# A change to a kernel

A Trainium2 kernel in raw Bass. Each change is traced through the code before it is run; then its result is given, and at the end why.

## The inputs

From the reference program:

~~~python
kernel_name = 'mk_hybrid_d1_jaxref_r8_982b76'
~~~

The reference program's inputs, by name, type and shape:

~~~text
L0_attn_a_x: float32 [4, 512, 128]
L0_attn_a_Wq: float32 [128, 128]
L0_attn_a_bq: float32 [128]
L0_attn_a_Wk: float32 [128, 128]
L0_attn_a_bk: float32 [128]
L0_attn_a_Wv: float32 [128, 128]
L0_attn_a_bv: float32 [128]
L0_attn_a_Wo: float32 [128, 128]
L0_attn_a_bo: float32 [128]
L0_attn_b_norm_g: float32 [128]
L0_attn_b_norm_b: float32 [128]
L0_attn_b_Wconcept: float32 [128, 128]
L0_attn_b_bconcept: float32 [128]
L0_attn_b_Wcg: float32 [128, 128]
L0_attn_b_bcg: float32 [128]
L0_attn_b_Wfg: float32 [64, 128]
L0_attn_b_bfg: float32 [64]
L0_attn_b_Wtg: float32 [1, 128]
L0_attn_b_btg: float32 [1]
L0_attn_b_Wband: float32 [4, 128]
L0_attn_b_bband: float32 [4]
L0_attn_b_Wsp: float32 [128, 128]
L0_attn_b_freq_importance: float32 [64]
L0_attn_b_log_decay: float32 [64]
L0_attn_b_frequencies: float32 [64]
L0_attn_b_dt: float32 [64]
L0_attn_b_Wgate: float32 [128, 128]
L0_attn_b_bgate: float32 [128]
L0_attn_b_Wfs: float32 [128, 128]
L0_attn_b_output_scale: float32 [1]
L0_attn_b_norm2_g: float32 [128]
L0_attn_b_norm2_b: float32 [128]
L0_attn_b_W1: float32 [512, 128]
L0_attn_b_b1: float32 [512]
L0_attn_b_W2: float32 [128, 512]
L0_attn_b_b2: float32 [128]
L0_ffn_W1: float32 [8, 512, 128]
L0_ffn_W2: float32 [8, 128, 512]
L0_ffn_Wr: float32 [8, 128]
~~~

## The kernel

This version passes the check below. Parts that the changes do not touch are left out, as marked.

~~~python
import math
from contextlib import ExitStack
import concourse.bass as bass
import numpy as np
from concourse import mybir
ALU = mybir.AluOpType
ACT = mybir.ActivationFunctionType
AX = mybir.AxisListType
F32 = mybir.dt.float32
BF16 = mybir.dt.bfloat16
I32 = mybir.dt.int32
U32 = mybir.dt.uint32
P = 128
B, S, D = 4, 512, 128
NT = B * S // P
TPB = S // P
EPS = 1e-5
ROUND = 12582912.0
NE, DFF = 8, 512
FT = DFF // P
NSLOT = (2 * NT * P + NE * (P - 1)) // P
GT = TPB
NG = NT // GT
# ... lines 24 to 26 left out
FIRST = (0, full_tiles(NG - 2), full_tiles(NG - 1), NSLOT)
STAGES = len(STAGE_GROUPS)
REGION = B * S + P
MW_PIECES = 4
ROW = D + 1
class Carver:
    def __init__(self, whole):
        self.whole, self.at = whole, 0
    def take(self, n):
        self.at += n
        return self.whole[:, self.at - n:self.at]
    def make(self, shape, dt=F32):
        a = self.take(math.prod(shape[1:])).bitcast(dt)
        if len(shape) == 3:
            return a.rearrange("p (a b) -> p a b", a=shape[1])
        if len(shape) == 4:
            return a.rearrange("p (a b c) -> p a b c", a=shape[1], b=shape[2])
        return a
class Chain:
    def __init__(self, engine, semaphore, base=0):
        self.engine, self.semaphore, self.count, self.base = engine, semaphore, 0, base
    def did(self, instruction):
        instruction.then_inc(self.semaphore, 1)
        self.count += 1
        return instruction
    def settle(self):
        self.engine.wait_ge(self.semaphore, self.base + self.count)
    def link(self, instruction):
        self.did(instruction)
        self.settle()
# ... lines 57 to 61 left out
    def sem(name):
        made.append(nc.alloc_semaphore(f"{tag}_{name}"))
        return made[-1]
# ... lines 65 to 74 left out
def over_slot_tiles(engine, step, steps=NSLOT + 3, begin=0):
# ... lines 76 to 80 left out
    for i in range(LOOPED, steps):
        step(i, i % 4)
class Router:
    def __init__(self, nc, ctx, c, mw, pads, xs_dram, s_weights):
        def sb(name, shape, dt=F32):
            return ctx.enter_context(nc.sbuf_tensor(f"r_{name}", shape, dt))
        self.c, self.mw, self.pad_rows, self.xs_dram, self.s_weights = c, mw, pads, xs_dram, s_weights
        self.stats = sb("stats", [P, NT, 6])
# ... lines 89 to 94 stand in the diff
        self.rest = sb("rest", [P, NT, NE])
        self.work = sb("work", [P, NT, NE])
        self.first = sb("first", [P, NT])
        self.oh = sb("oh", [P, 2, NT, NE])
        self.top = sb("top", [P, 2, NT])
        self.chosen = sb("chosen", [P, NT, NE], BF16)
        self.before = sb("before", [P, NT + 1, NE], BF16)
# ... lines 102 to 105 left out
        self.tiles = sb("tiles", [1, NE])
# ... lines 107 to 121 left out
    def begin(self, sem, x, bank_t, bank_r, bank_n):
        self.x, self.bank_t = x, bank_t
        self.logit_sums = lambda g: bank_r(g)[:, 0:GT * NE]
        self.rank_sums = lambda g: bank_r(g)[:, GT * NE:2 * GT * NE]
# ... lines 126 to 132 stand in the diff
        self.s_t = sem("router_T_psum")
        self.s_tc = sem("router_T_copied")
        self.s_lg = sem("logits")
        self.s_ch = sem("chosen")
        self.s_rank = sem("ranks")
        self.s_total = sem("totals")
# ... lines 139 to 141 left out
        self.s_slot = sem("slots")
        self.s_off = sem("expert_offsets")
# ... lines 144 to 146 left out
        self.chain = None
    def start(self, dve):
        self.chain = Chain(dve, self.s_chain)
# ... lines 150 to 195 stand in the diff
    def slots(self, dve, g):
        ch, ts = self.chain, slice(g * GT, (g + 1) * GT)
        dve.wait_ge(self.s_rank, g + 1)
        ch.link(dve.tensor_tensor(self.pos[:, ts, :], self.rank_sums(g).rearrange("p (t e) -> p t e", e=NE),
                                  bc(self.c["region"][:, :], GT, 1), ALU.add))
        for k in range(2):
            ch.did(dve.tensor_tensor(self.mine[:, ts, k, :], self.oh[:, k, ts, :], self.pos[:, ts, :], ALU.mult))
        ch.settle()
        ch.link(dve.tensor_reduce(self.slot[:, ts, :], self.mine[:, ts, :, :], AX.X, ALU.add))
        dve.tensor_copy(self.sloti[:, ts, :], self.slot[:, ts, :]).then_inc(self.s_slot, 1)
    def plan(self, dve, s):
        ch, c, tiles, taken = self.chain, self.c, self.tiles, self.taken
        at, last = slice(FIRST[s], FIRST[s + 1]), s == STAGES - 1
# ... lines 209 to 227 left out
        dve.tensor_scalar(self.eoff[:, at], eid, float(NE - 1), float(DFF), ALU.min, ALU.mult).then_inc(self.s_off, 1)
        ch.link(dve.tensor_reduce(first_tile, passed_tiles, AX.X, ALU.add))
        ch.link(dve.scalar_tensor_tensor(first_tile, place, taken[:, 0:1], first_tile, ALU.add, ALU.subtract))
        dve.wait_ge(self.s_off, 2 * s + 1)
        ch.link(dve.tensor_scalar(eid, eid, float(REGION), None, ALU.mult))
        dve.scalar_tensor_tensor(self.roff[:, at], first_tile, float(P), eid, ALU.mult, ALU.add).then_inc(self.s_off, 1)
# ... lines 234 to 238 left out
    def gates(self, dve):
        ch, gap, gate = self.chain, self.gap, self.gate
        dve.tensor_tensor(gap[:, :], self.top[:, 1, :], self.top[:, 0, :], ALU.subtract).then_inc(self.s_gap, 1)
        dve.wait_ge(self.s_egap, 1)
        ch.link(dve.tensor_scalar(gap[:, :], self.egap[:, :], 1.0, None, ALU.add))
        ch.link(dve.reciprocal(gate[:, 0, :], gap[:, :]))
# ... lines 245 to 253 stand in the diff
    def copy_T(self, act, g):
        act.wait_ge(self.s_t, g + 1)
        if g:
            act.wait_ge(self.s_lg, g)
        act.activation(self.xnT[:, :], self.bank_t(g), ACT.Copy).then_inc(self.s_tc, 1)
    def copy_rows(self, act, g):
        act.wait_ge(self.s_xn, (g + 1) * GT)
        act.activation(self.rows[:, 1, g * GT:(g + 1) * GT, 0:D], self.rows[:, 0, g * GT:(g + 1) * GT, 0:D],
                       ACT.Copy).then_inc(self.s_copy, 1)
    def gap_exponentials(self, act):
        act.wait_ge(self.s_gap, 1)
        act.activation(self.egap[:, :], self.gap[:, :], ACT.Exp).then_inc(self.s_egap, 1)
    def transposes(self, pe, g):
        pe.wait_ge(self.s_xn, GT * g + GT)
        if g:
            pe.wait_ge(self.s_tc, g)
        for t in range(GT):
            mm = pe.transpose(self.bank_t(g)[:, t * P:(t + 1) * P], self.rows[:, 0, GT * g + t, 0:D],
                              self.c["ident"][:, :])
        mm.then_inc(self.s_t, 1)
    def logits(self, pe, g):
        pe.wait_ge(self.s_weights, 16)
        pe.wait_ge(self.s_tc, g + 1)
        if g:
            pe.wait_ge(self.s_slot, g)
        for t in range(GT):
            mm = pe.matmul(self.logit_sums(g)[:, t * NE:(t + 1) * NE], self.xnT[:, t * P:(t + 1) * P],
                           self.mw["wr"][:, :], start=True, stop=True)
        mm.then_inc(self.s_lg, 1)
    def ranks(self, pe, g):
# ... lines 284 to 289 left out
    def totals(self, pe, s):
# ... lines 291 to 312 left out
    def scatter(self, pool, g, k, tiles=range(GT)):
# ... lines 314 to 322 left out
class Experts:
# ... lines 324 to 326 left out
        self.ps, self.x, self.c, self.mw, self.router = ps, x, c, mw, router
# ... lines 328 to 446 left out
    def scale_first(self, act):
        for t in range(NT):
            act.wait_ge(self.s_res[0][t // GT], 16)
            act.activation(self.ytok[:, 0, t, :], self.ytok[:, 0, t, :], ACT.Copy,
                           scale=self.router.gate[:, 0, t:t + 1]).then_inc(self.s_gated, 1)
# ... lines 452 to 470 left out
        sem = phase_semaphores(nc, ctx, "moe1")
# ... lines 472 to 496 left out
NH, DH = 16, 8
HG = 4
UNITS = B * NH // HG
GROUPS = NH // HG
# ... lines 501 to 506 left out
def attention(nc, ps, x, x_rows, c, consts, att, parts_dram, router, turns, experts, store, load_moe_weights, load_ssm_weights):
    with ExitStack() as ctx:
        def sb(name, shape, dt=F32):
            return ctx.enter_context(nc.sbuf_tensor(f"at_{name}", shape, dt))
        sem = phase_semaphores(nc, ctx, "at")
        w = {k: sb(f"w_{k}", list(v.shape)) for k, v in att.items()}
        hats = sb("hats", [P, 2, SLOTS, HG, S], BF16)
        hatq, hatk = hats[:, 0, :, :, :], hats[:, 1, :, :, :]
        vall = sb("vall", [P, NT, D])
        pt = store[:, 0:20 * S].rearrange("p (a k n) -> p a k n", a=2, k=5)
        vext = sb("vext", [P, TPB, NH, 32])
        mx = sb("mx", [P, 2, TPB, HG])
        mh = sb("mh", [P, TPB, 2, HG], BF16)
        mT = sb("mT", [2 * HG, S], BF16)
        oT = w["rotary"]
        rden = sb("rden", [P, NH])
        on = sb("on", [P, TPB, D])
        onT = w["wqk"]
        stats = sb("stats", [P, NT, 6])
        mv = sb("mv", [P, NT, 2])
        std = sb("std", [P, NT])
        rstd = sb("rstd", [P, NT])
        free = Carver(store)
        carve = free.take
        xn = carve(2 * TPB * D).rearrange("p (a t d) -> p a t d", a=2, d=D)
        xnT = carve(2 * S).rearrange("p (a t) -> p a t", a=2)
        rot = carve(4 * S).rearrange("p (k m t) -> p k m t", k=2, m=2)
        full = carve(4 * S).rearrange("p (a k t) -> p a k t", a=2, k=2)
        rest = carve(2 * S).rearrange("p (k t) -> p k t", k=2)
        part = carve(6 * S).bitcast(BF16).rearrange("p (a k i t) -> p a k i t", a=2, k=2, i=3)
# ... lines 537 to 541 left out
        s_mv, s_std, s_xn, s_t, s_xc = sem("moments"), sem("std"), sem("xn"), sem("xnT_psum"), sem("xnT_copied")
        s_pr, s_rot, s_v = sem("projected"), sem("rotated"), sem("values")
        s_full, s_p0, s_r1, s_p1, s_p2 = (sem(f"split{k}") for k in range(5))
        s_store = [sem(f"parts_stored{b}") for b in range(B)]
        s_hat = [sem(f"hat{i}") for i in range(SLOTS)]
        s_a, s_ar, s_b, s_e = sem("a_psum"), sem("a_max"), sem("b_psum"), sem("b_exp")
# ... lines 548 to 554 stand in the diff
        tail_bank = lambda b, r: ps[:, 4 + r % 2, :] if b == B - 1 else bankM
        router_bank = lambda g: bankM if g < NG - 2 else bankA(1)
        router.begin(sem, x, router_bank, router_bank, lambda s: router_bank(STAGE_GROUPS[s] - 1))
        turns.begin(sem)
        turns.later(sem)
        idle = Carver(router.rows[:, :, :, :].rearrange("p k t o -> p (k t o)"))
# ... lines 561 to 566 left out
        experts.begin(sem, {k: home.get(k, early).make(shape, dt) for k, (shape, dt) in Experts.SHAPES.items()}, staged=True)
        WQKV = ("wqk", "qk_bias", "wv", "rotary", "bv")
# ... lines 569 to 571 left out
        B_CHUNKS = [[(h, 0, 0, 0), (h, 1, 1, 0), (h, 3, 1, 384)] for h in range(4)] \
            + [[(h, 2, h // 2, 256 * (h % 2)) for h in range(4)]]
# ... lines 574 to 596 stand in the diff
                pe.wait_ge(s_xn, TPB * (b + 1))
                if b >= 2:
                    pe.wait_ge(s_xc, b - 1)
                for t in range(TPB):
                    mm = pe.transpose(ps[:, b % 2, t * P:(t + 1) * P], xn[:, b % 2, t, :], c["ident"][:, :])
                mm.then_inc(s_t, 1)
            def project(b):
# ... lines 604 to 609 left out
                if b >= 2:
                    pe.wait_ge(s_v, b - 1)
# ... lines 612 to 627 left out
            def b_chunk(u, k):
                n, slot = 5 * u + k, u % SLOTS
                if k == 0:
                    pe.wait_ge(s_md, 16 * (u + 1))
# ... lines 632 to 637 left out
            def pv(u, t):
                b, g = u // GROUPS, u % GROUPS
                pe.wait_ge(s_e, 5 * u + (4 if t < 2 else 5))
                pe.wait_ge(s_causal, 4 * u + t + 1)
                if t == 0:
                    if u:
                        pe.wait_ge(s_oc, u)
                    if g == 0:
                        pe.wait_ge(s_vx, b + 1)
# ... lines 647 to 651 left out
                if t == TPB - 1:
                    mm.then_inc(s_pv, 1)
            def max_rows(u):
                pe.wait_ge(s_mh, 2 * (u + 1))
                if u:
                    pe.wait_ge(s_mc, u)
                if u > GROUPS + 1 and tail_rounds_before(u):
# ... lines 659 to 669 stand in the diff
                                      mh[:, t, :, :].rearrange("p i h -> p (i h)"), c["ident_bf"][:, :])
                mm.then_inc(s_mt, 1)
            def tail(b, r):
# ... lines 673 to 680 stand in the diff
                    pe.wait_ge(s_tc, 6 * b + r - 1)
                if r == 5 and b == 0:
                    pe.wait_ge(s_wo, 32)
                for t in range(TPB):
                    to = dst[:, t * P:(t + 1) * P]
                    if r < 4:
                        mm = pe.transpose(to, oT[:, t, r * P:(r + 1) * P], c["ident"][:, :])
                    elif r == 4:
                        mm = pe.transpose(to, on[:, t, :], c["ident"][:, :])
# ... lines 690 to 697 stand in the diff
            pe.wait_ge(s_ident, 16)
            transposed(0)
            pe.wait_ge(s_wqkv, 16 * len(WQKV))
# ... lines 701 to 706 left out
            for u in range(2):
                for k in range(10):
                    a_chunk(u, k)
                    if (u, k) == (1, 1):
                        pe.wait_ge(s_v, B)
# ... lines 712 to 714 left out
            for u in range(UNITS):
                b, g = u // GROUPS, u % GROUPS
                for k in range(5):
# ... lines 718 to 720 left out
                    if u + 2 < UNITS:
                        a_chunk(u + 2, 2 * k + 1)
                    if u and k:
                        pv(u - 1, k - 1)
# ... lines 725 to 743 stand in the diff
            expert(3)
            tail(B - 1, 4)
            expert(4)
            router.ranks(pe, 2)
            tail(B - 1, 5)
# ... lines 749 to 751 left out
            pe.wait_ge(router.s_off, 4)
# ... lines 753 to 762 left out
        def _(dve):
            ch = Chain(dve, s_chain)
            def moments(b):
                dve.wait_ge(s_x[b], 16)
                for t in range(b * TPB, (b + 1) * TPB):
                    ch.did(dve.bn_stats(stats[:, t, :], x[:, t, :]))
                ch.settle()
                for t in range(b * TPB, (b + 1) * TPB):
                    dve.bn_aggr(mv[:, t, :], stats[:, t, :]).then_inc(s_mv, 1)
            def normalize(b):
                ts = slice(b * TPB, (b + 1) * TPB)
                dve.wait_ge(s_std, b + 1)
                ch.link(dve.reciprocal(rstd[:, ts], std[:, ts]))
                if b >= 2:
                    dve.wait_ge(s_t, b - 1)
                for t in range(TPB):
                    n = b * TPB + t
                    dve.tensor_scalar(xn[:, b % 2, t, :], x[:, n, :], mv[:, n, 0:1], rstd[:, n:n + 1],
                                      ALU.subtract, ALU.mult).then_inc(s_xn, 1)
# ... lines 782 to 801 left out
            def constants_bf():
# ... lines 803 to 805 left out
                dve.tensor_copy(c["before_bf"][:, :], c["before"][:, :]).then_inc(s_bf, 1)
# ... lines 807 to 823 left out
            def negate(u):
                dve.wait_ge(s_ar, 10 * (u + 1))
                if u:
                    dve.wait_ge(s_mt, u)
                dve.tensor_scalar(mh[:, :, 0, :], mx[:, u % 2, :, :], -1.0, None, ALU.mult).then_inc(s_mh, 1)
# ... lines 829 to 847 stand in the diff
                if r < 4:
# ... lines 849 to 854 stand in the diff
                                      bc(rden[:, :], DH, 2), ALU.mult).then_inc(s_tc, 1)
                elif r == 4:
                    dve.tensor_copy(onT[:, :], bank).then_inc(s_tc, 1)
                else:
# ... lines 859 to 871 stand in the diff
            moments(1)
            normalize(1)
# ... lines 874 to 876 left out
            moments(2)
# ... lines 878 to 891 left out
            router.start(dve)
            for u in range(2):
# ... lines 894 to 922 stand in the diff
            expert(2)
            tail(B - 1, 2)
            tail(B - 1, 3)
            router.first_choice(dve, 2)
            expert(3)
            router.second_choice(dve, 2)
            tail(B - 1, 4)
# ... lines 930 to 936 stand in the diff
            router.normalize(dve, 3)
            expert(7)
            router.first_choice(dve, 3)
            expert(8)
            router.second_choice(dve, 3)
# ... lines 942 to 950 left out
        def _(act):
            for k in WQKV:
                act.dma_start(w[k][tuple([slice(None)] * len(w[k].shape))], att[k]).then_inc(s_wqkv, 16)
            act.wait_ge(s_eps, 1)
            def deviations(b):
                act.wait_ge(s_mv, (b + 1) * TPB)
                act.activation(std[:, b * TPB:(b + 1) * TPB], mv[:, b * TPB:(b + 1) * TPB, 1], ACT.Sqrt,
                               bias=c["eps"][:, 0:1]).then_inc(s_std, 1)
            def copy_xnT(b):
# ... lines 960 to 962 left out
                act.activation(xnT[:, b % 2, :], ps[:, b % 2, :], ACT.Copy).then_inc(s_xc, 1)
            def first_parts(b):
                if b >= 2:
                    act.wait_ge(s_store[b - 2], 32)
                for k in range(2):
                    act.wait_ge(s_full, 2 * b + k + 1)
                    act.activation(part[:, b % 2, k, 0, :], full[:, b % 2, k, :], ACT.Copy).then_inc(s_p0, 1)
            def second_parts(b):
                for k in range(2):
                    act.wait_ge(s_r1, 2 * b + k + 1)
                    act.activation(part[:, b % 2, k, 1, :], rest[:, k, :], ACT.Copy).then_inc(s_p1, 1)
            def store(b):
                for k in range(2):
# ... lines 976 to 981 stand in the diff
                if g == 0 and b:
                    act.wait_ge(s_tt, 6 * (b - 1) + 4)
                act.activation(oT[:, g, :], bankO, ACT.Copy).then_inc(s_oc, 1)
            deviations(0)
            copy_xnT(0)
            deviations(1)
            copy_xnT(1)
            first_parts(0)
# ... lines 990 to 1000 left out
                second_parts(b)
                store(b)
# ... lines 1003 to 1025 stand in the diff
            expert(3)
            expert(4)
            expert(5)
            router.deviation(act, 3)
            expert(6)
            router.copy_T(act, 3)
# ... lines 1032 to 1040 left out
        def _(pool):
# ... lines 1042 to 1048 left out
            def third_parts(b):
                if b >= 2:
                    pool.wait_ge(s_store[b - 2], 32)
                for k in range(2):
                    pool.wait_ge(s_p1, 2 * b + k + 1)
                    pool.wait_ge(s_r1, 2 * b + k + 1)
                    pool.tensor_tensor(part[:, b % 2, k, 2, :], rest[:, k, :], part[:, b % 2, k, 1, :],
                                       ALU.subtract).then_inc(s_p2, 1)
            pool.memset(c["one_rows"][:, :], 1.0).then_inc(s_one, 1)
            pool.memset(vext[:, :, :, :], 0.0).then_inc(s_fill, 1)
            pool.wait_ge(s_fill, 1)
            pool.memset(vext[:, :, :, DH:DH + 1], 1.0).then_inc(s_fill, 1)
# ... lines 1061 to 1064 left out
            pool.wait_ge(s_xn, NT)
            for b in range(B):
                xb = x[:, b * TPB:(b + 1) * TPB, :]
                pool.tensor_tensor(xb, xb, bc(w["bo"][:, :], TPB, 1), ALU.add).then_inc(s_bo, 1)
            pool.wait_ge(s_const, 16 * (len(consts) - 1))
            for u in range(UNITS):
                for t in range(TPB):
                    pool.wait_ge(s_e, 5 * u + (4 if t < 2 else 5))
                    chunk, col = PLACE[0, t]
                    if t == 2:
                        own = pt[:, u % 2, chunk, :].rearrange("p (h q) -> p h q", h=HG)[:, :, 0:P]
                    else:
# ... lines 1077 to 1082 stand in the diff
                    pool.wait_ge(turns.s_made, 1)
                    router.numbers(pool)
                if u in SCATTERS:
                    router.scatter(pool, *SCATTERS[u])
# ... lines 1087 to 1108 left out
        def _(sp):
            def load_x(b):
                ts = slice(b * TPB, (b + 1) * TPB)
                sp.dma_start(x[:, ts, :], x_rows[:, ts, :]).then_inc(s_x[b], 16)
            def load_hats(u):
                b, g, slot = u // GROUPS, u % GROUPS, u % SLOTS
                of = lambda k, p: parts_dram[b, k, p].rearrange("(d h) t -> d h t", h=NH)[:, HG * g:HG * (g + 1), :]
                for i in range(3):
                    rows = slice(3 * i * DH, 3 * (i + 1) * DH)
# ... lines 1118 to 1173 left out
NF, NB = 64, 4
# ... lines 1175 to 1179 left out
NQ = 4
# ... lines 1181 to 1185 left out
class Moments:
    def __init__(self, sb, sem, tag):
        self.stats = sb(f"{tag}_stats", [P, NT, 6])
        self.mv = sb(f"{tag}_mv", [P, NT, 2])
        self.std = sb(f"{tag}_std", [P, NT])
        self.rstd = sb(f"{tag}_rstd", [P, NT])
        self.s_st, self.s_mv, self.s_std = sem(f"{tag}_stats"), sem(f"{tag}_moments"), sem(f"{tag}_std")
        self.s_rstd, self.s_done = sem(f"{tag}_rstd"), sem(f"{tag}_normalized")
    def moments(self, dve, src, g):
        for t in range(g * TPB, (g + 1) * TPB):
            dve.bn_stats(self.stats[:, t, :], src[:, t, :]).then_inc(self.s_st, 1)
        dve.wait_ge(self.s_st, (g + 1) * TPB)
        for t in range(g * TPB, (g + 1) * TPB):
            dve.bn_aggr(self.mv[:, t, :], self.stats[:, t, :]).then_inc(self.s_mv, 1)
    def root(self, act, eps, g):
        ts = slice(g * TPB, (g + 1) * TPB)
        act.wait_ge(self.s_mv, (g + 1) * TPB)
        act.activation(self.std[:, ts], self.mv[:, ts, 1], ACT.Sqrt, bias=eps[:, 0:1]).then_inc(self.s_std, 1)
    def normalize(self, dve, dst, src, g):
        ts = slice(g * TPB, (g + 1) * TPB)
        dve.wait_ge(self.s_std, g + 1)
        dve.reciprocal(self.rstd[:, ts], self.std[:, ts]).then_inc(self.s_rstd, 1)
        dve.wait_ge(self.s_rstd, g + 1)
        for t in range(g * TPB, (g + 1) * TPB):
            dve.tensor_scalar(dst[:, t, :], src[:, t, :], self.mv[:, t, 0:1], self.rstd[:, t:t + 1],
                              ALU.subtract, ALU.mult).then_inc(self.s_done, 1)
class Turns:
    EARLY = ("dt_row", "freq_row", "steps", "bias_rows", "fi_row", "fi_col", "log_decay")
    def __init__(self, nc, ctx, c, dram):
        def sb(name, shape, dt=F32):
            return ctx.enter_context(nc.sbuf_tensor(f"tu_{name}", shape, dt))
# ... lines 1217 to 1222 left out
        self.bias = sb("bias", [3, TOK], BF16)
# ... lines 1224 to 1235 left out
    def angles(self, pool, part, temp, rows3):
        if part == 0:
            self.on_pool = Chain(pool, self.s_chain)
        ch = self.on_pool
# ... lines 1240 to 1244 left out
        def halves(a, hi, lo):
# ... lines 1246 to 1266 left out
        elif part == 2:
            step = bc(self.w["steps"][:, :], NF, 2)
# ... lines 1269 to 1281 left out
        else:
            full, head, rest = self.w["bias_rows"][:, :], rows3[0], rows3[1]
# ... lines 1284 to 1312 left out
        for k, (src, scale) in enumerate(((0, TWO_PI), (0, TWO_PI), (1, TWO_PI), (1, -TWO_PI))):
            act.activation(self.trig[:, :, k, :], self.turn[:, src, :, :], ACT.Sin, scale=scale).then_inc(self.s_a, 1)
def ssm(nc, ps, x, c, w, weights_loaded, tables_loaded, router, turns):
    with ExitStack() as ctx:
        def sb(name, shape, dt=F32):
            return ctx.enter_context(nc.sbuf_tensor(f"sm_{name}", shape, dt))
        sem = phase_semaphores(nc, ctx, "sm")
# ... lines 1320 to 1326 left out
        stats = sb("stats", [P, NT, 6])
        mv = sb("mv", [P, NT, 2])
        std = sb("std", [P, 2, NT])
        rstd = sb("rstd", [P, 2, NT])
# ... lines 1331 to 1346 left out
        part = cut(5120, 512)
# ... lines 1348 to 1357 left out
        s_ch, s_set = sem("dve_chain"), sem("small_constants")
        s_mv, s_std, s_rstd, s_xh = sem("moments"), sem("std"), sem("rstd"), sem("xh")
        s_t, s_xc = sem("xnT_psum"), sem("xnT_copied")
        s_ps, s_pv, s_pb = sem("gates_psum"), sem("values_psum"), sem("band_psum")
# ... lines 1362 to 1381 left out
        bankL, bankO = ps[:, 2, :], ps[:, 3, :]
        router.begin(sem, x, lambda g: ps[:, 0, :], lambda g: ps[:, 1, :], lambda s: ps[:, 2, :])
        tiles = lambda b: slice(b * TPB, (b + 1) * TPB)
# ... lines 1385 to 1388 left out
        def _(dve):
            ch = Chain(dve, s_ch)
            def moments(b):
                for t in range(b * TPB, (b + 1) * TPB):
                    ch.did(dve.bn_stats(stats[:, t, :], x[:, t, :]))
                ch.settle()
                for t in range(b * TPB, (b + 1) * TPB):
                    dve.bn_aggr(mv[:, t, :], stats[:, t, :]).then_inc(s_mv, 1)
            def normalize(b):
                dve.wait_ge(s_std, 2 * (b + 1))
                dve.reciprocal(rstd[:, :, tiles(b)], std[:, :, tiles(b)]).then_inc(s_rstd, 1)
                dve.wait_ge(s_rstd, b + 1)
                if b >= 2:
                    dve.wait_ge(s_t, b - 1)
                for t in range(TPB):
                    n = b * TPB + t
                    dve.tensor_scalar(xh[:, b % 2, t, :], x[:, n, :], mv[:, n, 0:1], rstd[:, 1, n:n + 1],
                                      ALU.subtract, ALU.mult).then_inc(s_xh, 1)
# ... lines 1407 to 1465 left out
            def multiply(q):
# ... lines 1467 to 1473 left out
                last = twice(kx) if q == NQ - 1 else kre
# ... lines 1475 to 1547 left out
            def add(b):
                dve.wait_ge(s_o, b + 1)
                dve.wait_ge(s_xs, b + 1)
                xb = x[:, tiles(b), :]
# ... lines 1552 to 1588 left out
        def _(pool):
# ... lines 1590 to 1607 left out
            def bias_x(b):
                pool.wait_ge(s_xh, TPB * (b + 1))
                xb = x[:, tiles(b), :]
# ... lines 1611 to 1635 left out
            for b in range(B):
                xb = x[:, tiles(b), :]
# ... lines 1638 to 1644 left out
        def _(act):
# ... lines 1646 to 1649 left out
                act.activation(std[:, 0, tiles(b)], var, ACT.Sqrt, bias=c["eps"][:, 0:1]).then_inc(s_std, 1)
                act.activation(std[:, 1, tiles(b)], var, ACT.Sqrt, bias=eps2[:, 0:1], scale=1.0 + EPS).then_inc(s_std, 1)
            def affine(b):
# ... lines 1653 to 1655 left out
                act.activation(xnT[:, b % 2, :], bankT, ACT.Identity, bias=w["norm_gb"][:, 1:2],
                               scale=w["norm_gb"][:, 0:1]).then_inc(s_xc, 1)
# ... lines 1658 to 1695 left out
            def gelu(b):
                for f in range(FT):
# ... lines 1698 to 1700 left out
                    act.activation(hid[:, b % 2, f, :], bankH(f), ACT.Gelu,
                                   bias=w["b1"][:, f:f + 1]).then_inc(s_hg, 1)
# ... lines 1703 to 1912 left out
    rows = lambda a: np.ascontiguousarray(np.broadcast_to(np.asarray(a, f).reshape(1, -1), (P, np.size(a))))
# ... lines 1914 to 1923 left out
    rows = np.zeros((2 * NE * P, ROW), np.float32)
# ... lines 1925 to 1979 left out
    rows = lambda a: np.ascontiguousarray(np.broadcast_to(a.reshape(1, -1), (P, a.size)))
# ... lines 1981 to 1983 left out
    bias = np.concatenate([g("bfg"), g("btg"), g("bcg"), g("bgate"), g("bconcept")])
# ... lines 1985 to 2009 left out
    rows = lambda a: np.ascontiguousarray(np.broadcast_to(a[None, :], (P, P)))
# ... lines 2011 to 2029 left out
def whole(nc, x_dram, out_dram, pads, consts, att, ssm_w, moe_w):
    whole_of = lambda t: t[tuple([slice(None)] * len(t.shape))]
    with ExitStack() as ctx:
        ps = ctx.enter_context(nc.psum_tensor("ps", [P, 8, S], F32))
# ... lines 2034 to 2043 left out
        router = Router(nc, ctx, c, mw, pads, xs, s_wr)
# ... lines 2045 to 2091 left out
~~~

## The check

Each version is built for the chip and then run in the instruction-level simulator with its race detector on. The run must end, and the outputs must be finite and agree with the reference within bounds. A version can fail by a data race, a semaphore race, a deadlock, NaN or inf, wrong values, a read of memory that it has not written, or a refusal by the build. The simulator fills memory that was never written with NaN and refuses most reads of bytes that still belong to an earlier tile.

## Change 1, to the kernel above

~~~diff
--- before.py
+++ after.py
@@ -89,6 +89,7 @@
         self.mv = sb("mv", [P, NT, 2])
         self.std = sb("std", [P, NT])
         self.rstd = sb("rstd", [P, NT])
+        self.step = sb("step", [P, NT])
         self.rows = sb("rows", [P, 2, NT, ROW])
         self.xnT = sb("xnT", [P, GT * P])
         self.lg = sb("lg", [P, NT, NE])
@@ -126,7 +127,7 @@
         self.total_sums = lambda s: bank_n(s)[:, 2 * GT * NE:2 * GT * NE + NE]
         self.s_chain = sem("router_chain")
         self.s_mv = sem("router_moments")
-        self.s_std = sem("router_std")
+        self.s_ln, self.s_std = sem("router_ln"), sem("router_std")
         self.s_number = sem("row_numbers")
         self.s_xn = sem("router_rows")
         self.s_copy = sem("second_rows")
@@ -150,46 +151,70 @@
         self.chain.did(dve.memset(self.taken[:, :], 0.0))
         self.chain.did(dve.memset(self.reached[:, 0:1], 0.0))
         self.chain.link(dve.memset(self.before[:, 0, :], 0.0))
-    def moments(self, dve, g):
+    def moments(self, dve, g, tiles=range(GT)):
         ch = self.chain
-        for t in range(g * GT, (g + 1) * GT):
-            ch.did(dve.bn_stats(self.stats[:, t, :], self.x[:, t, :]))
+        for t in tiles:
+            n = g * GT + t
+            ch.did(dve.bn_stats(self.stats[:, n, :], self.x[:, n, :]))
         ch.settle()
-        for t in range(g * GT, (g + 1) * GT):
-            dve.bn_aggr(self.mv[:, t, :], self.stats[:, t, :]).then_inc(self.s_mv, 1)
+        for t in tiles:
+            n = g * GT + t
+            dve.bn_aggr(self.mv[:, n, :], self.stats[:, n, :]).then_inc(self.s_mv, 1)
+    def refine(self, dve, g):
+        ch, ts = self.chain, slice(g * GT, (g + 1) * GT)
+        seed, work, rstd = self.std[:, ts], self.step[:, ts], self.rstd[:, ts]
+        dve.wait_ge(self.s_std, g + 1)
+        ch.link(dve.tensor_tensor(work, seed, seed, ALU.mult))
+        ch.link(dve.scalar_tensor_tensor(work, self.mv[:, ts, 1], EPS, work, ALU.add, ALU.mult))
+        ch.link(dve.tensor_scalar(work, work, -0.5, 1.5, ALU.mult, ALU.add))
+        ch.link(dve.tensor_tensor(rstd, seed, work, ALU.mult))
+    def rescale(self, dve, g, tiles=range(GT)):
+        for t in tiles:
+            n = g * GT + t
+            dve.tensor_scalar(self.rows[:, 0, n, 0:D], self.x[:, n, :], self.mv[:, n, 0:1], self.rstd[:, n:n + 1],
+                              ALU.subtract, ALU.mult).then_inc(self.s_xn, 1)
     def normalize(self, dve, g):
-        ts = slice(g * GT, (g + 1) * GT)
-        dve.wait_ge(self.s_std, g + 1)
-        self.chain.link(dve.reciprocal(self.rstd[:, ts], self.std[:, ts]))
-        for t in range(g * GT, (g + 1) * GT):
-            dve.tensor_scalar(self.rows[:, 0, t, 0:D], self.x[:, t, :], self.mv[:, t, 0:1], self.rstd[:, t:t + 1],
-                              ALU.subtract, ALU.mult).then_inc(self.s_xn, 1)
-    def first_max(self, dve, g, src, k):
+        self.refine(dve, g)
+        self.rescale(dve, g)
+    def highest(self, dve, g, src, k):
         ch, ts = self.chain, slice(g * GT, (g + 1) * GT)
-        work, top, first = self.work[:, ts, :], self.top[:, k, ts], self.first[:, ts]
+        work, top = self.work[:, ts, :], self.top[:, k, ts]
         ch.link(dve.tensor_reduce(top, src[:, ts, :], AX.X, ALU.max))
         ch.link(dve.tensor_tensor(work, src[:, ts, :], bc(top, NE, 2), ALU.is_equal))
         ch.link(dve.tensor_tensor(work, work, bc(self.c["falling"][:, :], GT, 1), ALU.mult))
+    def first_of(self, dve, g, k):
+        ch, ts = self.chain, slice(g * GT, (g + 1) * GT)
+        work, first = self.work[:, ts, :], self.first[:, ts]
         ch.link(dve.tensor_reduce(first, work, AX.X, ALU.max))
         ch.link(dve.tensor_tensor(self.oh[:, k, ts, :], work, bc(first, NE, 2), ALU.is_equal))
+    def choice(self, dve, g, part):
+        ch, ts = self.chain, slice(g * GT, (g + 1) * GT)
+        if part == 0:
+            if g:
+                dve.wait_ge(self.s_ch, g)
+            dve.wait_ge(self.s_lg, g + 1)
+            ch.link(dve.tensor_copy(self.lg[:, ts, :], self.logit_sums(g).rearrange("p (t e) -> p t e", e=NE)))
+            self.highest(dve, g, self.lg, 0)
+        elif part == 1:
+            self.first_of(dve, g, 0)
+            ch.link(dve.scalar_tensor_tensor(self.rest[:, ts, :], self.oh[:, 0, ts, :], -3e38, self.lg[:, ts, :],
+                                             ALU.mult, ALU.add))
+        elif part == 2:
+            self.highest(dve, g, self.rest, 1)
+            self.first_of(dve, g, 1)
+        else:
+            ch.link(dve.tensor_tensor(self.chosen[:, ts, :], self.oh[:, 0, ts, :], self.oh[:, 1, ts, :], ALU.add))
+            for t in range(g * GT, (g + 1) * GT):
+                m = dve.tensor_tensor(self.before[:, t + 1, :], self.before[:, t, :], self.chosen[:, t, :], ALU.add)
+                if t + 1 < (g + 1) * GT:
+                    ch.link(m)
+            m.then_inc(self.s_ch, 1)
     def first_choice(self, dve, g):
-        ch, ts = self.chain, slice(g * GT, (g + 1) * GT)
-        if g:
-            dve.wait_ge(self.s_ch, g)
-        dve.wait_ge(self.s_lg, g + 1)
-        ch.link(dve.tensor_copy(self.lg[:, ts, :], self.logit_sums(g).rearrange("p (t e) -> p t e", e=NE)))
-        self.first_max(dve, g, self.lg, 0)
+        self.choice(dve, g, 0)
+        self.choice(dve, g, 1)
     def second_choice(self, dve, g):
-        ch, ts = self.chain, slice(g * GT, (g + 1) * GT)
-        ch.link(dve.scalar_tensor_tensor(self.rest[:, ts, :], self.oh[:, 0, ts, :], -3e38, self.lg[:, ts, :],
-                                         ALU.mult, ALU.add))
-        self.first_max(dve, g, self.rest, 1)
-        ch.link(dve.tensor_tensor(self.chosen[:, ts, :], self.oh[:, 0, ts, :], self.oh[:, 1, ts, :], ALU.add))
-        for t in range(g * GT, (g + 1) * GT):
-            m = dve.tensor_tensor(self.before[:, t + 1, :], self.before[:, t, :], self.chosen[:, t, :], ALU.add)
-            if t + 1 < (g + 1) * GT:
-                ch.link(m)
-        m.then_inc(self.s_ch, 1)
+        self.choice(dve, g, 2)
+        self.choice(dve, g, 3)
     def choose(self, dve, g):
         self.first_choice(dve, g)
         self.second_choice(dve, g)
@@ -245,9 +270,11 @@
         dve.tensor_tensor(gate[:, 1, :], gate[:, 0, :], self.egap[:, :], ALU.mult).then_inc(self.s_gate, 1)
         dve.wait_ge(self.s_gate, 1)
     def deviation(self, act, g):
+        ts = slice(g * GT, (g + 1) * GT)
         act.wait_ge(self.s_mv, (g + 1) * GT)
-        act.activation(self.std[:, g * GT:(g + 1) * GT], self.mv[:, g * GT:(g + 1) * GT, 1], ACT.Sqrt,
-                       bias=self.c["eps"][:, 0:1]).then_inc(self.s_std, 1)
+        act.activation(self.std[:, ts], self.mv[:, ts, 1], ACT.Ln, bias=self.c["eps"][:, 0:1]).then_inc(self.s_ln, 1)
+        act.wait_ge(self.s_ln, g + 1)
+        act.activation(self.std[:, ts], self.std[:, ts], ACT.Exp, scale=-0.5).then_inc(self.s_std, 1)
     def copies(self, act, g):
         self.copy_T(act, g)
         self.copy_rows(act, g)
@@ -548,7 +575,7 @@
         s_pv, s_oc, s_vx, s_fill = sem("pv"), sem("o_copied"), sem("values_placed"), sem("fill")
         s_mh, s_mt, s_mc, s_md = sem("max_negated"), sem("maxT_psum"), sem("maxT_copied"), sem("max_rows")
         s_tt, s_tc, s_rd = sem("tail_psum"), sem("tail_read"), sem("denominator")
-        s_causal, s_bo = sem("causal"), sem("bo_added")
+        s_causal, s_bo, s_add = sem("causal"), sem("bo_added"), sem("attention_added")
         bankA = lambda k: ps[:, k % 2, :]
         chunkB = lambda k: ps[:, 2 + 2 * (k % 2):4 + 2 * (k % 2), :]
         bankO, bankM = ps[:, 6, :], ps[:, 7, :]
@@ -574,23 +601,25 @@
         PLACE = {(h, k): (n, S * bank + col) for n, ch in enumerate(B_CHUNKS) for h, k, bank, col in ch}
         def tail_rounds_before(u):
             b, g = (u - 1) // GROUPS, (u - 1) % GROUPS
-            return max(0, 6 * (b - 1) + (0, 0, 4, 6)[g])
-        TAIL = {(1, 1): 0, (1, 2): 1, (1, 3): 2, (1, 4): 3, (2, 1): 4, (2, 2): 5}
+            return max(0, 6 * (b - 1) + (0, 0, 3, 6)[g])
+        TAIL = {(1, 2): 0, (1, 3): 1, (1, 4): 2, (2, 0): 3, (2, 1): 4, (2, 2): 5}
         unit = lambda g, k, q: (GROUPS * (q + 1) + g, k)
-        early_groups = range(NG - 2)
-        ROUTE_DVE = {}
-        ROUTE_PE, ROUTE_ACT = {}, {}
-        for q in early_groups:
-            ROUTE_DVE |= {unit(2, 2, q): [("moments", q)], unit(2, 4, q): [("normalize", q)],
-                          unit(3, 3, q): [("first_choice", q)], unit(3, 4, q): [("second_choice", q)],
-                          unit(4, 2, q): [("slots", q)]}
-            ROUTE_PE |= {unit(3, 1, q): [("transposes", q)], unit(3, 2, q): [("logits", q)], unit(4, 1, q): [("ranks", q)]}
-            ROUTE_ACT |= {unit(2, 3, q): [("deviation", q)], unit(3, 1, q): [("copies", q)]}
-        v = UNITS - GROUPS
-        ROUTE_PE[v, 3] = [("totals", 0)]
-        ROUTE_DVE[v, 4] = [("plan", 0)]
-        ROUTE_DVE[v + 2, 2] = [("moments", NG - 2)]
-        SCATTERS = {unit(4, 4, 0)[0]: (0, 0), unit(4, 4, 0)[0] + 1: (0, 1), unit(4, 4, 1)[0]: (1, 0), unit(4, 4, 1)[0] + 1: (1, 1)}
+        ROUTE_DVE, ROUTE_PE, ROUTE_ACT, SCATTERS = {}, {}, {}, {}
+        halves = (range(0, 2), range(2, 4))
+        for q in range(B - 1):
+            ROUTE_DVE |= {unit(2, 4, q): [("moments", q, halves[0])], unit(3, 0, q): [("moments", q, halves[1])],
+                          unit(3, 1, q): [("refine", q)], unit(3, 2, q): [("rescale", q, halves[0])],
+                          unit(3, 3, q): [("rescale", q, halves[1])]}
+            ROUTE_PE |= {unit(3, 3, q): [("transposes", q)]}
+            ROUTE_ACT |= {unit(3, 0, q): [("deviation", q)], unit(3, 4, q): [("copies", q)]}
+        for q in range(NG - 2):
+            ROUTE_DVE |= {unit(4, 2, q): [("choice", q, 0)], unit(4, 3, q): [("choice", q, 1)],
+                          unit(4, 4, q): [("choice", q, 2)], unit(5, 0, q): [("choice", q, 3)], unit(5, 1, q): [("slots", q)]}
+            ROUTE_PE |= {unit(4, 1, q): [("logits", q)], unit(5, 1, q): [("ranks", q)]}
+            SCATTERS |= {unit(5, 0, q)[0]: (q, 0), unit(6, 0, q)[0]: (q, 1)}
+        ROUTE_ACT[unit(3, 4, NG - 2)] = [("copy_T", NG - 2)]
+        ROUTE_PE[UNITS - 2, 3] = [("totals", 0)]
+        ROUTE_DVE[UNITS - 2, 3] = [("plan", 0)]
         @block.tensor
         def _(pe):
             def transposed(b):
@@ -659,11 +688,11 @@
                     pe.wait_ge(s_tc, tail_rounds_before(u))
                 b, g = (u - 1) // GROUPS, (u - 1) % GROUPS
                 if b >= 2 and g == 0:
+                    pe.wait_ge(router.s_tc, b - 1)
+                if b >= 2 and g == 1:
                     pe.wait_ge(router.s_ch, b - 1)
-                if b >= 2 and g == 1:
+                if b >= 2 and g == 2:
                     pe.wait_ge(router.s_slot, b - 1)
-                    if b == B - 1:
-                        pe.wait_ge(router.s_off, 2)
                 out = bankM.bitcast(BF16)
                 for t in range(TPB):
                     mm = pe.transpose(out[0:2 * HG, t * P:(t + 1) * P],
@@ -673,8 +702,8 @@
                 last, dst = b == B - 1, tail_bank(b, r)
                 if r == 0:
                     pe.wait_ge(s_oc, GROUPS * (b + 1))
-                if r in (0, 4) and not last:
-                    pe.wait_ge(s_mc, min(GROUPS * (b + 1) + 3 + r // 4, UNITS))
+                if r in (0, 3) and not last:
+                    pe.wait_ge(s_mc, min(GROUPS * (b + 1) + 3 + r // 3, UNITS))
                 if (b or r) and (not last or r >= 4):
                     pe.wait_ge(s_tc, 6 * b + r)
                 elif r >= 2:
@@ -690,8 +719,8 @@
                     else:
                         mm = pe.matmul(to, onT[:, t * P:(t + 1) * P], w["wo"][:, :], start=True, stop=True)
                 mm.then_inc(s_tt, 1)
-            def route(what, group, u):
-                if what in ("transposes", "ranks"):
+            def route(u, what, group):
+                if group < NG - 2 and what in ("transposes", "logits", "ranks"):
                     pe.wait_ge(s_mc, min(u + 2, UNITS))
                 {"transposes": router.transposes, "logits": router.logits, "ranks": router.ranks,
                  "totals": router.totals}[what](pe, group)
@@ -725,19 +754,20 @@
                     if k == 0 and u + 1 < UNITS:
                         max_rows(u + 1)
                     if b and (g, k) in TAIL:
+                        if (g, k) == (1, 2) and b >= 2:
+                            pe.wait_ge(router.s_slot, b - 1)
                         tail(b - 1, TAIL[g, k])
-                    for what, group in ROUTE_PE.get((u, k), ()):
-                        route(what, group, u)
+                    for what in ROUTE_PE.get((u, k), ()):
+                        route(u, *what)
             def expert(i):
                 experts.tensor(pe, i, i % 4)
             expert(0)
             for t in range(TPB):
                 pv(UNITS - 1, t)
-            router.transposes(pe, 2)
+            router.logits(pe, 2)
             expert(1)
             tail(B - 1, 0)
             tail(B - 1, 1)
-            router.logits(pe, 2)
             expert(2)
             tail(B - 1, 2)
             tail(B - 1, 3)
@@ -829,19 +859,6 @@
                 dve.wait_ge(s_mh, 2 * u + 1)
                 dve.scalar_tensor_tensor(mh[:, :, 1, :], mx[:, u % 2, :, :], -1.0, mh[:, :, 0, :],
                                          ALU.mult, ALU.subtract).then_inc(s_mh, 1)
-            def rows_copy(u):
-                dve.wait_ge(s_mt, u + 1)
-                if u:
-                    dve.wait_ge(s_md, 16 * u)
-                dve.tensor_copy(mT[:, :], bankM.bitcast(BF16)[0:2 * HG, 0:S]).then_inc(s_mc, 1)
-            def place_values(b):
-                if b:
-                    dve.wait_ge(s_pv, GROUPS * b)
-                else:
-                    dve.wait_ge(s_fill, 2)
-                    dve.wait_ge(s_v, B)
-                src = vall[:, b * TPB:(b + 1) * TPB, :].rearrange("p t (h d) -> p (t h) d", d=DH)
-                dve.tensor_copy(vext[:, :, :, 0:DH].rearrange("p t h d -> p (t h) d"), src).then_inc(s_vx, 1)
             def tail(b, r):
                 bank = tail_bank(b, r)
                 dve.wait_ge(s_tt, 6 * b + r + 1)
@@ -849,6 +866,8 @@
                     o = bank.rearrange("p (h c) -> p h c", c=32)
                     if b or r:
                         dve.wait_ge(s_tc, 6 * b + r)
+                    if r == 0 and b:
+                        dve.wait_ge(s_add, b)
                     dve.reciprocal(rden[:, :], o[:, :, DH]).then_inc(s_rd, 1)
                     dve.wait_ge(s_rd, 4 * b + r + 1)
                     dve.tensor_tensor(on[:, r, :].rearrange("p (h d) -> p h d", d=DH), o[:, :, 0:DH],
@@ -859,13 +878,13 @@
                     dve.wait_ge(s_bo, b + 1)
                     xb = x[:, b * TPB:(b + 1) * TPB, :]
                     dve.tensor_tensor(xb, bank.rearrange("p (t d) -> p t d", d=D), xb, ALU.add).then_inc(s_tc, 1)
-            def route(what, group):
+            def route(what, group, *which):
                 if what == "moments":
-                    dve.wait_ge(s_tc, 6 * (group + 1))
-                if (what, group) == ("normalize", 0):
+                    dve.wait_ge(s_add, group + 1)
+                if (what, group) == ("rescale", 0):
                     dve.wait_ge(turns.s_made, 1)
-                {"moments": router.moments, "normalize": router.normalize, "first_choice": router.first_choice,
-                 "second_choice": router.second_choice, "slots": router.slots, "plan": router.plan}[what](dve, group)
+                {"moments": router.moments, "refine": router.refine, "rescale": router.rescale, "choice": router.choice,
+                 "slots": router.slots, "plan": router.plan}[what](dve, group, *which)
             dve.memset(c["eps"][:, :], EPS).then_inc(s_eps, 1)
             moments(0)
             normalize(0)
@@ -894,29 +913,21 @@
                 for k in range(10):
                     a_max(u, k)
                 negate(u)
-                if u == 0:
-                    rows_copy(u)
-            place_values(0)
             for u in range(UNITS):
                 b, g = u // GROUPS, u % GROUPS
                 for k in range(5):
                     if u + 2 < UNITS:
                         a_max(u + 2, 2 * k)
                         a_max(u + 2, 2 * k + 1)
-                    if k == 0 and u + 1 < UNITS:
-                        rows_copy(u + 1)
-                    if g == 0 and b and k == 3:
-                        place_values(b)
-                    if b and (g, k) in TAIL:
+                    if b and TAIL.get((g, k), 4) < 4:
                         tail(b - 1, TAIL[g, k])
-                    for what, group in ROUTE_DVE.get((u, k), ()):
-                        route(what, group)
+                    for what in ROUTE_DVE.get((u, k), ()):
+                        route(*what)
                 if u + 2 < UNITS:
                     negate(u + 2)
             def expert(i):
                 experts.vector(dve, i, i % 4)
             expert(0)
-            router.normalize(dve, 2)
             expert(1)
             tail(B - 1, 0)
             tail(B - 1, 1)
@@ -930,7 +941,7 @@
             expert(4)
             router.slots(dve, 2)
             tail(B - 1, 5)
-            route("moments", 3)
+            router.moments(dve, 3)
             expert(5)
             router.plan(dve, 1)
             expert(6)
@@ -976,6 +987,25 @@
                     act.wait_ge(s_p2, 2 * b + k + 1)
                     act.dma_start(parts_dram[b, k].rearrange("i p t -> p i t"),
                                   part[:, b % 2, k, :, :]).then_inc(s_store[b], 16)
+            def rows_copy(u):
+                act.wait_ge(s_mt, u + 1)
+                if u:
+                    act.wait_ge(s_md, 16 * u)
+                act.activation(mT[:, :], bankM.bitcast(BF16)[0:2 * HG, 0:S], ACT.Copy).then_inc(s_mc, 1)
+            def place_values(b):
+                if b:
+                    act.wait_ge(s_pv, GROUPS * b)
+                else:
+                    act.wait_ge(s_fill, 2)
+                    act.wait_ge(s_v, B)
+                src = vall[:, b * TPB:(b + 1) * TPB, :].rearrange("p t (h d) -> p (t h) d", d=DH)
+                act.activation(vext[:, :, :, 0:DH].rearrange("p t h d -> p (t h) d"), src, ACT.Copy).then_inc(s_vx, 1)
+            def tail(b, r):
+                act.wait_ge(s_tt, 6 * b + r + 1)
+                if r == 4:
+                    act.activation(onT[:, :], tail_bank(b, r), ACT.Copy).then_inc(s_tc, 1)
+                else:
+                    act.activation(on[:, :, :].rearrange("p t d -> p (t d)"), tail_bank(b, r), ACT.Copy).then_inc(s_tc, 1)
             def o_copy(u):
                 b, g = u // GROUPS, u % GROUPS
                 act.wait_ge(s_pv, u + 1)
@@ -1003,23 +1033,30 @@
             turns.dt_gate(act)
             for b in (2, 3):
                 act.wait_ge(s_store[b], 32)
+            rows_copy(0)
+            place_values(0)
             for u in range(UNITS):
+                b, g = u // GROUPS, u % GROUPS
                 for k in range(5):
                     n = 5 * u + k
                     act.wait_ge(s_b, n + 1)
                     if k == 0 and u >= 2:
                         act.wait_ge(s_pv, u - 1)
                     act.activation(pt[:, u % 2, k, :], chunkB(n).rearrange("p a b -> p (a b)"), ACT.Exp).then_inc(s_e, 1)
+                    if k == 0 and u + 1 < UNITS:
+                        rows_copy(u + 1)
                     if k == 4 and u:
                         o_copy(u - 1)
+                        if b and g == 0:
+                            place_values(b)
+                    if b and TAIL.get((g, k), 0) >= 4:
+                        tail(b - 1, TAIL[g, k])
                     for part_, group in ROUTE_ACT.get((u, k), ()):
-                        (router.deviation if part_ == "deviation" else router.copies)(act, group)
+                        {"deviation": router.deviation, "copies": router.copies, "copy_T": router.copy_T}[part_](act, group)
             def expert(i):
                 experts.scalar(act, i, i % 4)
-            router.deviation(act, 2)
             expert(0)
             o_copy(UNITS - 1)
-            router.copy_T(act, 2)
             expert(1)
             expert(2)
             router.copy_rows(act, 2)
@@ -1077,6 +1114,11 @@
                         own = pt[:, u % 2, 0:HG, col:col + P]
                     pool.affine_select(out=own, in_=own, compare_op=ALU.is_ge, fill=0.0, base=0,
                                        pattern=[[0, HG], [1, P]], channel_multiplier=-1).then_inc(s_causal, 1)
+                if u // GROUPS and u % GROUPS == 1:
+                    b = u // GROUPS - 1
+                    xb = x[:, b * TPB:(b + 1) * TPB, :]
+                    pool.wait_ge(s_tc, 6 * (b + 1))
+                    pool.tensor_tensor(xb, xb, on[:, :, :], ALU.add).then_inc(s_add, 1)
                 if u < turns.PARTS:
                     turns.angles(pool, u, angle_temp, bias_temp)
                 if u == turns.PARTS:
~~~

### Trace

1. The diff, hunk by hunk.
 - Router gains `step` [P, NT] (64 bytes per partition) and semaphore `s_ln`.
 - `moments` takes a tile range. `normalize` splits into `refine` and `rescale`. The choices split into `highest`, `first_of` and `choice` parts 0 to 3.
 - `deviation` becomes Ln, then Exp with scale -0.5, on ScalarE.
 - Attention gains `s_add`. `tail_rounds_before`, `TAIL` and the ROUTE tables change.
 - PE: the `max_rows` waits, the `tail` wait on `s_mc`, `route`, and the places of `transposes`/`logits` of group 2 change.
 - DVE: `rows_copy` and `place_values` leave; `tail` gains an `s_add` wait; `route("moments")` waits on `s_add`; the in-loop tail runs only rounds below 4; `route("moments", 3)` becomes `router.moments(dve, 3)`.
 - ACT gains `rows_copy`, `place_values`, and `tail` rounds 4 and 5. Pool gains the residual add into `x`.

2. Refinement values. Does Ln then Exp give a valid seed? exp(-0.5·ln(var+eps)) is the reciprocal root. `refine` forms seed², times (var+EPS), then 1.5 - 0.5·that, times seed, which is one Newton step. Every stage is a `ch.link`. The Exp reads `std` after `act.wait_ge(self.s_ln, g + 1)`. `step` is written by the first `tensor_tensor` before its read. This closes.

3. Schedule keys. `unit(g, k, q)` is (4(q+1)+g, k). DVE for q=0: moments (6,4) and (7,0), refine (7,1), rescale (7,2) and (7,3), choice (8,2), (8,3), (8,4), (9,0), slots (9,1). For q=2: moments (14,4), (15,0), up to rescale (15,3). Plan is at (14,3), after slots of q=1 at (13,1). No DVE key collides, so `|=` loses nothing there.

4. Bank 7 (`bankM`) sharing. `max_rows(9)`, issued in unit 8, has b=2, g=0 and waits `router.s_tc` >= 1; transposes 0 were issued at (7,3) and copied at (7,4). Logits 0 at (8,1) wait `s_mc` >= 10, so `max_rows(9)` has been copied. `max_rows(10)` waits `router.s_ch` >= 1, given by choice part 3 at (9,0). Ranks at (9,1) wait `s_mc` >= 11. `tail` round 0 at (9,2) waits `router.s_slot` >= 1, given at (9,1). Round 3 at (10,0) waits `s_mc` >= 12, met by `rows_copy(11)`. Each user follows the previous reader.

5. Does moving rounds 4 and 5 stall? In unit 14 for batch 2, PE issues rounds 4 and 5 at k=1 and k=2, and ACT answers at the same k with `s_tc` 17 and 18. Pool at unit 13 waits `s_tc` >= 18 only after its unit 13 masks, so `pv(13)`, issued in unit 14, has its `s_causal` counts. Pool's `s_add` reaches 3, and moments 2 at (14,4) wait for 3. `place_values(b)` waits `s_pv` >= 4b, and PE issues `pv(u-1, 3)` at k=4. No cycle shows.

6. Buffer `on`. ACT round 5 overwrites it after `s_tt` for round 5. PE issued that round after its round 4 transposes and after `s_tc` for `onT`, so the reads of `on` are done. Pool reads it after `s_tc` >= 6(b+1). DVE's round 0 of the next batch waits `s_add` >= b. For b=3 that is 3, which Pool reaches at unit 13. Closed.

7. Pool's new add to `x` follows its own `bo` add, with no direct `s_bo` wait. Is that read ordered? Its `s_tc` wait traces back through ACT, PE `pv` and `s_causal` to later Pool masks. The Trainium skill says each Pool core serves its own partitions of successive instructions in order, and a completion needs all eight cores; a completed later mask therefore implies a completed `bo` add. The path closes it.

8. The removed waits on DVE. `rows_copy` and `place_values` move with theirs. The old `route("moments", 3)` executed `dve.wait_ge(s_tc, 6 * (group + 1))`, that is `s_tc` >= 24. The new `router.moments(dve, 3)` bypasses `route`. Does something else give that wait?
 The neighbours in the DVE tail sequence are `router.slots(dve, 2)`, `tail(B - 1, 5)`, `router.moments(dve, 3)`, `expert(5)`. Round 5 of batch 3 stays on DVE and ends with `dve.tensor_tensor(xb, bank..., xb, ALU.add).then_inc(s_tc, 1)`, where `xb` is `x[:, 12:16, :]`. That increment takes `s_tc` from 23 to 24.
 `moments` with g=3 begins at t=0, n=12 with `dve.bn_stats(self.stats[:, n, :], self.x[:, n, :])`. No wait precedes it; `ch.settle()` comes only after all four reads. Tiles 12 to 15 are therefore read right behind the instruction that writes them.

9. Does being on one engine order the pair? The Trainium skill, on VectorE, says that the drain between operations does not make a same-engine read-after-write safe, with stale tail columns measured, and that a semaphore or an intervening operation removes this. The first `bn_stats` has no intervening operation at all. The rest of the kernel settles each such pair with `ch.link` or a wait, for example `dve.wait_ge(s_mh, 2 * u + 1)` in `negate`. The write of `x[:, 12:16, :]` and the `bn_stats` reads are thus unordered. For groups 0 to 2 the `s_add` wait covers the same hazard; group 3 has no substitute.

10. Remaining places. Batch 3's round 4 stays on DVE and writes `onT`; PE waits `s_tc` before reading it. `rescale` of group 0 keeps the `turns.s_made` wait. Group 2's `transposes` at (15,3) use `bankA(1)`, whose last `a_chunk` was issued in unit 13. Nothing firm is found there.

11. Weighing. Values, schedule and bank hand-overs hold in the printed lines. The dropped `s_tc` >= 24 wait is present on every schedule and leaves an adjacent write and read of `x` unordered. The forecast is a report from the race detector at the first `bn_stats` of group 3.

Verdict before the run: it fails with a data race (chance of passing: 7 in 100).

### Result

The version deadlocked.

~~~text
DeadlockException: Deadlock detected!
simulate(): machine quiescent with 8 timeline(s) still parked — deadlock:
  Core 0: PE waits for ACT, ACT waits for PE.
  The program has branches, so an instruction said to be still to come may never run.
  Core 0: PE is stuck at I-806 (EventSemaphore, just before kernel.py:716): at_maxT_copied (Sem151) is 7 and must be >= 8. ACT I-5448 (Activation, kernel.py:994) would add 1, but comes 4 instructions after I-5442, where ACT is stuck; 8 more instructions would add to it.
  Core 0: ACT is stuck at I-5442 (Activation, kernel.py:1014): at_tail_psum (Sem153) is 3 and must be >= 4. PE I-810 (Matmult, kernel.py:716) would add 1, but comes 4 instructions after I-806, where PE is stuck; 20 more instructions would add to it.
  Core 0: PL is stuck at I-6085 (TensorTensor, kernel.py:1121): at_tail_read (Sem154) is 3 and must be >= 6. DVE I-3808 (TensorTensor, kernel.py:873) would add 1, but comes 2 instructions after I-3805, where DVE is stuck; 20 more instructions would add to it.
  Core 0: DVE is stuck at I-3805 (EventSemaphore, just before kernel.py:871): at_tail_psum (Sem153) is 3 and must be >= 4. PE I-810 (Matmult, kernel.py:716) would add 1, but comes 4 instructions after I-806, where PE is stuck; 20 more instructions would add to it.
  Core 0: SP is stuck at I-6602 (DMACopy, kernel.py:1166): at_maxT_copied (Sem151) is 7 and must be >= 8. ACT I-5448 (Activation, kernel.py:994) would add 1, but comes 4 instructions after I-5442, where A
~~~

## Trying a fix

ACT holds `at_tail_psum` (`s_tt`) at 3 and waits for 4. That is `act.wait_ge(s_tt, 6 * (b - 1) + 4)` in `o_copy(4)`, called at ACT (5,4). The fourth increment is PE's `tail(0, 3)`, which the new `TAIL` puts at (6,0). It first waits for `s_mc` >= 4 + 3 + 1 = 8, PE's own line. The eighth copy is `rows_copy(7)`, now on ACT at (6,0), behind the stuck `o_copy(4)`. The new place of round 3 sets off the cycle; Pool and DVE wait behind it, and SP's line is cut. The repair can run `o_copy` of a batch's first unit after `rows_copy`, yet before `pv(5, 0)` at (6,1) waits for `s_oc` >= 5. Moving round 3 back would meet the ranks schedule. Two separate hand-overs are mended: totals against `bankM`'s ACT reader, and step 9's `moments`.

~~~diff
--- before.py
+++ after.py
@@ -723,4 +723,6 @@
                 if group < NG - 2 and what in ("transposes", "logits", "ranks"):
                     pe.wait_ge(s_mc, min(u + 2, UNITS))
+                if what == "totals":
+                    pe.wait_ge(s_tc, 6 * (B - 1))
                 {"transposes": router.transposes, "logits": router.logits, "ranks": router.ranks,
                  "totals": router.totals}[what](pe, group)
@@ -942,4 +944,5 @@
             router.slots(dve, 2)
             tail(B - 1, 5)
+            dve.wait_ge(s_tc, 6 * B)
             router.moments(dve, 3)
             expert(5)
@@ -1046,5 +1049,7 @@
                     if k == 0 and u + 1 < UNITS:
                         rows_copy(u + 1)
-                    if k == 4 and u:
+                    if k == 0 and b and g == 2:
+                        o_copy(u - 2)
+                    if k == 4 and u and not (b and g == 1):
                         o_copy(u - 1)
                         if b and g == 0:
~~~

At (6,0), (10,0) and (14,0) ACT now copies the maxima first, PE can issue round 3, and `o_copy` follows before `pv` needs it; the order of `s_oc` is unchanged. The wait for 18 is met by ACT at (14,2), and the wait for 24 by DVE's preceding add. The remaining risk is a second fault in left-out expert, scatter or totals lines, since the deadlock stopped the run at unit 6. A pass is more likely than not. Chance of passing: 72 in 100.

The patched version passed the check.

The run confirms that the cycle is gone and that the check passes; the patched version was not run on a chip. `o_copy(4)`, `o_copy(8)` and `o_copy(12)` now stand behind `rows_copy(7)`, `rows_copy(11)` and `rows_copy(15)` in ACT's queue, so the patch cures the fault. Their waits for round 3 are unchanged, and the change itself had already put round 3 at (6,0) ahead of `pv(5, 0)` at (6,1) in PE's queue. The `totals` hunk rests on left-out lines, which the try did not say. No run tested it or the wait for 24 alone.

## Why change 1 failed

An in-order queue cannot pass its own wait, so an increment that needs a later instruction of the waiting queue never comes. The rule follows from the code and the message.

Before the change, `o_copy` had the same wait, but round 3 ran at (1, 4) with no `s_mc` wait of its own, and `rows_copy` was on DVE.

A chip would hang too; the Trainium skill on debugging hangs lists unsatisfiable semaphore waits as a cause.

The trace in hindsight. Step 5 went wrong. It closed with "No cycle shows" after tracing only rounds 4 and 5 around units 13 and 14 and the wait in `place_values`. Step 4 had noted "Round 3 at (10,0) waits `s_mc` >= 12, met by `rows_copy(11)`" and assumed that ACT would get there. The printed `o_copy` answers that: `o_copy(8)`, in unit 9, k = 4, waits for `s_tt` >= 6 + 4 = 10, which is that same round 3. The copy of this cycle in batch 0 stops the run first. No step examined the `s_tt` wait in `o_copy`.

Steps 8 and 9 found a separate fault, the lost `s_tc` >= 24 before group 3's `bn_stats`. The failing run stopped with PE in unit 6, long before it, so no run tested whether a race would be reported there. The patched version restores the wait with `dve.wait_ge(s_tc, 6 * B)`. Step 11 ranked that later fault first and said that the schedule held, which is false.

Step 4 also closed too early with "Each user follows the previous reader", and step 11 repeated it for the bank hand-overs. Neither traced `totals` 0, which the change moves to (14, 3), right after batch 2's round 5 at (14, 2) wrote `bankM`. No printed line makes PE wait there for ACT's read of that round, and the patched version adds `pe.wait_ge(s_tc, 6 * (B - 1))` before `totals`. That `totals` 0 shares `bankM` is likely but inferred, since `STAGE_GROUPS` and the body of `totals` are not printed, and the failing run stopped before it.

To carry over. When a change delays a producing round or moves a copy to another engine's queue, list for each old wait on that round what now precedes its increment, and check that none of it stands behind the wait on the same queue, starting with the first batch.
